# A change to a kernel

A Trainium2 kernel in Tile. Each change is traced through the code before it is run; then its result is given, and at the end why.

## The inputs

From the reference program:

~~~python
kernel_name = 'mk_conv_preact_d2_conv_nhwc256_1cafa3'
def setup_inputs(seed: int = 0):
    np.random.seed(seed)
    _w = jnp.asarray
    def _rec_inputs():
        import jax
        import jax.numpy as jnp
        _gk = jax.random.key(seed)
        x = -0.0003929 + 0.9999 * jax.random.normal(jax.random.fold_in(_gk, 1), (16, 64, 64, 256), jnp.float32)
        return x
    x = _rec_inputs()
    def _L0_conv_setup():
        import jax, jax.numpy as jnp
        import numpy as np
        HEADS = 8
        DIM_HEAD = 32
        SCALE = DIM_HEAD ** (-0.5)
        key = jax.random.key(seed)
        k1, k2, k3 = jax.random.split(key, 3)
        B, H, W, C = (16, 64, 64, 256)
        hidden = HEADS * DIM_HEAD
        x = jax.random.normal(k1, (B, H, W, C), dtype=jnp.float32)
        w_qkv = jax.random.normal(k2, (C, 3 * hidden), dtype=jnp.float32) * (1.0 / np.sqrt(C))
        w_out = jax.random.normal(k3, (hidden, C), dtype=jnp.float32) * (1.0 / np.sqrt(hidden))
        return {'x': x, 'w_qkv': w_qkv, 'w_out': w_out}
    _L0_conv_all = _L0_conv_setup()
    _L0_conv_in = {k: v for k, v in _L0_conv_all.items() if k in ('w_qkv', 'w_out', )}
    del _L0_conv_all
    def _L1_conv_setup():
        import jax, jax.numpy as jnp
        import numpy as np
        KSZ = 7
        HEADS, HS = (8, 32)
        F = HEADS * HS
        def _unfold(x, k):
            p = (k - 1) // 2
            B, H, W, C = x.shape
            xp = jnp.pad(x, ((0, 0), (p, p), (p, p), (0, 0)))
            pats = [xp[:, i:i + H, j:j + W, :] for i in range(k) for j in range(k)]
            return jnp.stack(pats, axis=-1)
        key = jax.random.key(seed)
        ks = jax.random.split(key, 8)
        B, H, W, C = (2, 64, 64, 256)
        s = 1.0 / np.sqrt(C).astype(np.float32)
        return {'x': jax.random.normal(ks[0], (B, H, W, C), jnp.float32), 'Wq': jax.random.normal(ks[1], (C, F), jnp.float32) * s, 'bq': jnp.zeros((F,), jnp.float32), 'Wk': jax.random.normal(ks[2], (C, F), jnp.float32) * s, 'bk': jnp.zeros((F,), jnp.float32), 'Wv': jax.random.normal(ks[3], (C, F), jnp.float32) * s, 'bv': jnp.zeros((F,), jnp.float32), 'emb0': jax.random.normal(ks[4], (F // 2, KSZ, 1), jnp.float32), 'emb1': jax.random.normal(ks[5], (F // 2, 1, KSZ), jnp.float32)}
    _L1_conv_all = _L1_conv_setup()
    _L1_conv_in = {k: v for k, v in _L1_conv_all.items() if k in ('Wq', 'bq', 'Wk', 'bk', 'Wv', 'bv', 'emb0', 'emb1', )}
    del _L1_conv_all
    return {
        "x": x,
        "L0_conv_w_qkv": _L0_conv_in["w_qkv"],
        "L0_conv_w_out": _L0_conv_in["w_out"],
        "L1_conv_Wq": _L1_conv_in["Wq"],
        "L1_conv_bq": _L1_conv_in["bq"],
        "L1_conv_Wk": _L1_conv_in["Wk"],
        "L1_conv_bk": _L1_conv_in["bk"],
        "L1_conv_Wv": _L1_conv_in["Wv"],
        "L1_conv_bv": _L1_conv_in["bv"],
        "L1_conv_emb0": _L1_conv_in["emb0"],
        "L1_conv_emb1": _L1_conv_in["emb1"],
    }
~~~

## The kernel

This version passes the check below. Parts that the changes do not touch are left out, as marked.

~~~python
from contextlib import ExitStack
import numpy as np
import concourse.bass as bass
import concourse.tile as tile
from concourse import mybir
from concourse._compat import with_exitstack
from concourse.masks import make_identity
F32 = mybir.dt.float32
BF16 = mybir.dt.bfloat16
I32 = mybir.dt.int32
AF = mybir.ActivationFunctionType
ALU = mybir.AluOpType
AX = mybir.AxisListType
PSUM = bass.MemoryType.PSUM
DRAM = bass.MemoryType.DRAM
P = 128
W = 64
C = 256
HEADS, HD = 8, 32
NS = 8
NT = W * W
KS, PAD = 7, 3
WP = 72
NB = WP // 8
WIN = 8 + 2 * PAD
NCH = WIN // 2 * WIN
RING = 16
SLOTS = 2 * RING + KS - 1
BIG = 1e30
SCALE = HD**-0.5
ORDERED = {mybir.EngineType.PE, mybir.EngineType.Activation, mybir.EngineType.DVE, mybir.EngineType.SP}
SEQUENCE = ((0, 1), (0, 2), (0, 3), (0, 0), (1, 2), (1, 3), (1, 0), (1, 1))
KEYED = (2, 3, 4, 5, 6, 7, 1, 0)
ORDER = (6, 7, 0, 1, 2, 3, 4, 5)
EDGE = (5, 3)
LATE = ((), (0, 1, 2), (3, 4, 5), (), (6, 7, 8))
SUMS = ((0, 18), (18, 42), (42, 64))
AHEAD = {3: (("k", 0, 2), ("k", 0, 3)), 4: (("k", 0, 4),), 5: (("q", 0, 1, 0),), 6: (("q", 0, 1, 1),), 7: (("k", 0, 5),)}
JOBS = {
# ... lines 40 to 66 left out
STORED = ((3,), (4, 5), (6, 7), (1, 2, 0), (5,), (6, 7), (0, 1), (2, 3, 4))
RELOADED = {20: (5,), 23: (6,), 27: (0,), 28: (1,), 30: (2, 4), 31: (3,)}
MEASURED = {24: (5,), 27: (6,), 28: (7,), 29: (0,), 30: (1,), 32: (2, 4), 33: (3,)}
FIRST, LAST = 0, 1
def placements():
    plan = {}
    for n, job in JOBS.items():
        if job[0] == "k" and job[2] == 0:
            parts = ((1, FIRST, 0, (0, 1)), (1, LAST, 1, (2, 3)))
        elif n % 5 == 1 and n < max(JOBS):
            parts = ((1, FIRST, 0, (0, 1, 2, 3)),)
        elif n % 5 == 3:
# ... lines 79 to 83 left out
        for later, when, engine, heads in parts:
            plan.setdefault((n + later, when), []).append((n, engine, heads))
    return plan
PLACED = placements()
def block_order():
    pos = np.arange(NT).reshape(W, W)
    edge = [pos[16 * g : 16 * g + 16, a:e].ravel() for g in range(4) for a, e in ((0, EDGE[0]), (W - EDGE[1], W))]
    inner = [pos[:, 8 * u - PAD : 8 * u - PAD + 8].ravel() for u in range(1, NB - 1)]
    return np.concatenate(edge + inner)
C_GRP, C_DSEL, C_RING, C_STAT, C_HSEL = 0, 128, 352, 384, 512
C_COLS = 768
# ... lines 95 to 101 left out
    for hg in range(2):
# ... lines 103 to 119 left out
class Net:
    def __init__(self, tc, cp, io):
# ... lines 122 to 124 left out
        def tile_of(shape, name):
            return cp.tile(shape, F32, tag=name, name=name)
# ... lines 127 to 142 left out
    def positions(self, psum, spare):
        tc, nc, cp, io = self.tc, self.nc, self.cp, self.io
        self.wpos = cp.tile([P, 2, 2 * 32], F32, tag="wpos", name="wpos")
        self.biases = cp.tile([P, 5], F32, tag="biases", name="biases")
        nc.sync.dma_start(self.biases[:, 0:2], io["bk"].rearrange("(k p) -> p k", p=P), allow_slow_non_contiguous=True)
        nc.sync.dma_start(self.biases[:, 2:4], io["bq"].rearrange("(k p) -> p k", p=P), allow_slow_non_contiguous=True)
        both = spare[:, 0].rearrange("p (a k c) -> p a k c", a=2, k=2)
# ... lines 150 to 158 left out
        for hg in range(2):
            for h in range(4):
                rows = slice(32 * h, 32 * h + 32)
                nc.vector.tensor_copy(emb_bd[rows, hg, :KS, h], emb_sb[rows, hg])
            emb = emb_bd[:, hg].rearrange("p a b -> p (a b)")
            pt = psum(f"wqT{hg}")
            for k in range(2):
                nc.tensor.transpose(pt[:, k * P : (k + 1) * P], wq_sb[:, k, hg * P : (hg + 1) * P], self.ident)
            nc.vector.tensor_copy(wqT[:, hg], pt[:, :C])
            for k in range(2):
                pe = psum(f"we{hg}{k}")
                nc.tensor.matmul(pe[:, :32], wqT[:, hg, k * P : (k + 1) * P], emb, start=True, stop=True)
                nc.vector.tensor_copy(self.wpos[:, k, 32 * hg : 32 * hg + 32], pe[:, :32])
            pb = psum(f"be{hg}")
            nc.tensor.matmul(pb[:32, :1], emb, self.biases[:, 2 + hg : 3 + hg], start=True, stop=True)
            for a in range(2):
                p0 = 64 * a + 32 * hg
                nc.vector.tensor_copy(self.biases[p0 : p0 + 32, 4:5], pb[:32, :1])
    def residues(self, psum):
        tc, nc, cp, io, ident = self.tc, self.nc, self.cp, self.io, self.ident
        cpk = io["cpk"]
        def tile_of(shape, name):
            return cp.tile(shape, F32, tag=name, name=name)
# ... lines 182 to 194 left out
        with tc.tile_pool(name="setup", bufs=1) as sp:
            wq_sb = sp.tile([P, 2, C], F32, tag="wq", name="wq_sb")
            nc.sync.dma_start(wq_sb, io["wq"].rearrange("(k p) f -> p k f", p=P))
            bq_sb = sp.tile([P, 2], F32, tag="bq", name="bq_sb")
            nc.sync.dma_start(bq_sb, io["bq"].rearrange("(k p) -> p k", p=P), allow_slow_non_contiguous=True)
            csel = sp.tile([P, C_STAT - C_DSEL], F32, tag="csel", name="csel")
            nc.sync.dma_start(csel, cpk[:, C_DSEL:C_STAT])
            hsel = sp.tile([P, 2, P], F32, tag="hsel", name="hsel")
            nc.sync.dma_start(hsel.rearrange("p a b -> p (a b)"), cpk[:, C_HSEL:C_COLS])
            emb_sb = sp.tile([P, 2, KS], F32, tag="emb", name="emb_sb")
            nc.sync.dma_start(emb_sb[:, 0], io["emb0"].rearrange("p a b -> p (a b)"))
            nc.sync.dma_start(emb_sb[:, 1], io["emb1"].rearrange("p a b -> p (a b)"))
            emb_bd = sp.tile([P, 2, 4, KS], F32, tag="embbd", name="emb_bd")
            nc.gpsimd.memset(emb_bd, 0.0)
            bqs = sp.tile([P, 2, 2], F32, tag="bqs", name="bqs")
            nc.gpsimd.memset(bqs, 0.0)
            wqT = sp.tile([P, 2, C], F32, tag="wqT", name="wqT")
            for hg in range(2):
                for h in range(4):
                    rows = slice(32 * h, 32 * h + 32)
                    nc.vector.tensor_copy(emb_bd[rows, hg, h], emb_sb[rows, hg])
                    d0 = 64 * (h % 2)
                    nc.vector.tensor_copy(bqs[d0 : d0 + 32, hg, h // 2 : h // 2 + 1], bq_sb[rows, hg : hg + 1])
                pt = psum(f"wqT{hg}")
                for k in range(2):
                    nc.tensor.transpose(pt[:, k * P : (k + 1) * P], wq_sb[:, k, hg * P : (hg + 1) * P], ident)
# ... lines 221 to 228 left out
                for k in range(2):
                    pe = psum(f"we{hg}{k}")
                    nc.tensor.matmul(
                        pe[:, : 4 * KS],
# ... lines 233 to 242 left out
                for pl in range(2):
                    sel = sp.tile([P, P], F32, tag="sel", name=f"sel{hg}{pl}")
                    nc.vector.tensor_scalar(sel, hsel[:, pl], bq_sb[:, hg : hg + 1], None, ALU.mult)
                    pb = psum(f"be{hg}{pl}")
                    nc.tensor.matmul(pb[:, :KS], sel, emb_sb[:, hg], start=True, stop=True)
                    be = sp.tile([P, KS], F32, tag="be", name=f"be{hg}{pl}_sb")
                    nc.vector.tensor_copy(be, pb[:, :KS])
                    prod = sp.tile([P, RING, KS], F32, tag="prod", name=f"prod{hg}{pl}")
# ... lines 251 to 256 left out
                    red = sp.tile([P, RING], F32, tag="red", name=f"red{hg}{pl}")
# ... lines 258 to 265 left out
                    )
    def group_stats(self, stats, eps, small, psum, name):
        result = []
        for _ in self.group_steps(stats, eps, small, psum, name, result):
            pass
        return result
    def group_steps(self, stats, eps, small, psum, name, result):
        nc = self.nc
        mv = small.tile([P, 2, 2], F32, tag="mv", name=f"mv{name}")
# ... lines 275 to 277 left out
        rhs = small.tile([P, 2, 1], F32, tag="gn1", name=f"gn1{name}")
# ... lines 279 to 282 left out
        mean = small.tile([P, 2], F32, tag="gnm", name=f"gnm{name}")
        nc.vector.tensor_copy(mean, pm[:, 0:2])
        d = small.tile([P, 2], F32, tag="gnd", name=f"gnd{name}")
# ... lines 286 to 291 left out
        ve = small.tile([P, 2], F32, tag="gnv", name=f"gnv{name}")
        nc.vector.tensor_scalar(ve, pv[:, 0:2], eps, None, ALU.add)
        rstd = small.tile([P, 2], F32, tag="gnr", name=f"gnr{name}")
        nc.gpsimd.tensor_tensor(rstd, ve, self.neghalf.to_broadcast([P, 2]), ALU.pow)
        result += [mean, rstd]
    def half_steps(self, stats, k, eps, small, psum, name, mean, rstd):
        nc = self.nc
        mv = small.tile([P, 2], F32, tag=f"hmv{k}", bufs=1, name=f"hmv{name}_{k}")
# ... lines 300 to 302 left out
        d = small.tile([P, 1], F32, tag=f"hd{k}", bufs=1, name=f"hd{name}_{k}")
# ... lines 304 to 306 left out
        psum = yield
        nc.tensor.matmul(psum[:, 0:1], self.grp, d, start=True, stop=True)
        ve = small.tile([P, 1], F32, tag=f"hve{k}", bufs=1, name=f"hve{name}_{k}")
        nc.vector.tensor_scalar(ve, psum[:, 0:1], eps, None, ALU.add)
        nc.gpsimd.tensor_tensor(rstd[:, k : k + 1], ve, self.neghalf, ALU.pow)
        yield
    def normalise(self, dst, src, mean, rstd, k):
        self.nc.vector.tensor_scalar(dst, src, mean[:, k : k + 1], rstd[:, k : k + 1], ALU.subtract, ALU.mult)
    def spread(self, mean, psum, small, name):
        nc = self.nc
        pmu = psum(f"pmu{name}")
        for k in range(2):
            nc.tensor.transpose(pmu[:, k * P : (k + 1) * P], mean[:, k : k + 1].to_broadcast([P, P]), self.ident)
        mu = small.tile([P, C], F32, tag="mu", bufs=1, name=f"mu{name}")
        nc.vector.tensor_copy(mu, pmu[:, :C])
        return mu
    def output_weights(self, cc, rstd, psum, cT, w2, name):
        nc = self.nc
        pct = psum(f"pct{name}")
        for hg in range(2):
# ... lines 327 to 334 left out
        for hg in range(2):
# ... lines 336 to 344 left out
        for hg in range(2):
            nc.vector.tensor_tensor(self.ctx_bd[hg], pxs[hg][:, :P], self.blockdiag, ALU.mult)
        for hg in range(2):
            pw = psum(f"pw{name}_{hg}")
            nc.tensor.matmul(pw[:, :C], self.ctx_bd[hg], self.wout_sb[:, hg], start=True, stop=True)
            nc.vector.tensor_scalar(w2[:, hg], pw[:, :C], SCALE, None, ALU.mult)
    def residue(self, hg, r, small, name):
# ... lines 352 to 357 left out
        comb = small.tile([P, 2, RING], F32, tag="comb", name=f"comb{name}")
# ... lines 359 to 365 left out
    def values(self, s, xn, pv, v4):
        nc = self.nc
        pv = pv.rearrange("p a (t c) -> p (a t) c", c=C)
        for t in range(4):
            n0 = s * 512 + t * P
            for k in range(2):
                nc.tensor.matmul(pv[:, t], xn[:, k, n0 : n0 + P], self.wv_sb[:, k], start=(k == 0), stop=(k == 1))
        v4 = v4.rearrange("p (t c) -> p t c", c=C)
        nc.vector.tensor_tensor(v4, pv, self.bv_sb.unsqueeze(1).to_broadcast([P, 4, C]), ALU.add)
        return v4
def attention_fast(tc, io, ok):
    nc = tc.nc
    with ExitStack() as ctx:
        cp = ctx.enter_context(tc.tile_pool(name="cp", bufs=1))
        ps = ctx.enter_context(tc.tile_pool(name="ps", bufs=1, space=PSUM))
        double = [ps.tile([P, 2, 512], F32, tag=f"pd{i}", name=f"pd{i}") for i in range(2)]
        single = [ps.tile([P, 512], F32, tag=f"ps{i}", name=f"ps{i}") for i in range(4)]
        turn = [0]
        def psum2():
            turn[0] += 1
            return double[turn[0] % 2]
        def bank(name):
            return psum2()[:, 0]
        xc, xt, out, vpad, pos = io["xc"], io["xt"], io["out"], io["vpad"], io["pos"]
        B = xc.shape[0]
        img = [[cp.tile([P, NT], F32, tag=f"img{k}{i}", name=f"img{k}{i}") for i in range(2)] for k in range(2)]
        for j in range(4):
            for k in range(2):
                for t in ORDER[2 * j : 2 * j + 2]:
                    sl = slice(t * 512, (t + 1) * 512)
                    nc.sync.dma_start(img[k][0][:, sl], xc[0, :, k, sl])
        n = Net(tc, cp, io)
        qq = cp.tile([P, 2, NT], F32, tag="qq", name="qq")
        kaug = [cp.tile([P, NB, WP, 8], F32, tag=f"kaug{i}", name=f"kaug{i}") for i in range(2)]
        w2 = cp.tile([P, 2, C], F32, tag="w2", name="w2")
        wpos = cp.tile([P, 2, 64], F32, tag="wposn", name="wposn")
        wq, wv = (cp.tile([P, 2, C], F32, tag=f"w{i}n", name=f"w{i}n") for i in "qv")
        wk = w2
        bias = cp.tile([P, 5], F32, tag="bias", name="bias")
        bv = cp.tile([P, C], F32, tag="bvn", name="bvn")
        ones = cp.tile([P, HD], F32, tag="ones", name="ones")
        nc.gpsimd.memset(ones, 1.0)
        nb = cp.tile([P, P], BF16, tag="nb", name="nb")
        nc.gpsimd.memset(nb, -BIG / 32)
        bits = cp.tile([P, 2], BF16, tag="bits", name="bits")
        for i in range(2):
            nc.gpsimd.memset(bits[:, i : i + 1], float(i))
        tops = cp.tile([P, 32], F32, tag="tops", name="tops")
        others = cp.tile([P, 32], F32, tag="others", name="others")
        nc.gpsimd.memset(tops, 0.0)
        nc.gpsimd.memset(others, 0.0)
        work = ctx.enter_context(tc.tile_pool(name="work", bufs=7))
        tail = ctx.enter_context(tc.tile_pool(name="tail", bufs=1))
        vbuf = [cp.tile([P, 2 * NB * P], F32, tag=f"vbuf{i}", name=f"vbuf{i}") for i in range(2)]
        qx = cp.tile([P, 2, 1024], F32, tag="qx", name="qx")
        turns = [cp.tile([P, 384], F32, tag=f"turn{i}", name=f"turn{i}") for i in range(2)]
        small = ctx.enter_context(tc.tile_pool(name="small", bufs=2))
        def work_tile(name):
            return work.tile([P, 1024], F32, tag="work", name=name)
        def watch(total, x, w):
            nc.gpsimd.tensor_tensor(total[:, :w], total[:, :w], x, ALU.add)
        def strip(s):
            return slice(s * 512, (s + 1) * 512)
        def halves(b):
            return [img[0][0], img[1][b % 2]], [img[0][1], img[1][1 - b % 2]]
        windows = [v.rearrange("p (c j d) -> p c j d", j=2, d=P) for v in vbuf]
        def tokens_of(q):
            return vbuf[q % 2][:, : 8 * (C + 1)].rearrange("p (t c) -> p t c", c=C + 1)
        def load_tokens(b, q, t0=0, t1=8):
            t = tokens_of(q)
            nc.gpsimd.memset(t[:, t0:t1, C : C + 1], 1.0)
            nc.sync.dma_start(t[:, t0:t1, :C], xt[b, q, :, t0:t1])
        def strip_stats(st, x, k, s):
            nc.vector.bn_stats(st[:, k, s], x[k][:, strip(s)])
        def stats_tile(name):
            return small.tile([P, 2, NS, 6], F32, tag="st", bufs=1, name=name)
        def normalise(xn, x, mean, rstd, s):
            for k in range(2):
                n.normalise(xn[k][:, strip(s)], x[k][:, strip(s)], mean, rstd, k)
        def pieces(s):
            if s:
                yield s, 0, 8, 8 * s - PAD, lambda a: a.rearrange("p (r w) -> p r w", w=8)
                return
            for u, p0, m, n0, w in ((0, PAD, EDGE[0], 0, 0), (NB - 1, 0, EDGE[1], 16 * EDGE[0], W - EDGE[1])):
                def view(a, m=m, n0=n0):
                    part = a.rearrange("p (g n) -> p g n", g=4)[:, :, n0 : n0 + 16 * m]
                    return part.rearrange("p g (r w) -> p g r w", w=m)
                yield u, p0, m, w, view
        def by_rows(a, like):
            return a.rearrange("p (g r) w -> p g r w", g=4) if len(like.shape) == 4 else a
        def fill_rings():
            for d in pos:
                part = d[RING : 2 * RING].rearrange("s h r w -> (s h) (r w)")
                nc.sync.dma_start(part, qq[:W, 0])
# ... lines 460 to 474 left out
        def layer0(b, x, xn, mean, rstd, ready, midway=None):
            mu = None
            pc, other = single[:2], single[2:]
            eq = {}
            qv = qq.rearrange("p g (h n) -> p (g h) n", h=4)
            def first(p):
                return ORDER[p // 2] * 512 + (p % 2) * 2 * P
            def queries_keys(p):
                ps = psum2()
                for t in range(2):
                    n0 = first(p) + t * P
                    for k in range(2):
                        nc.tensor.matmul(
# ... lines 488 to 492 left out
                z = small.tile([P, 2, HEADS], F32, tag="qz", name=f"qz{b}_{p}")
                nc.vector.tensor_reduce(z, q4, AX.X, ALU.add)
                r = small.tile([P, 2, HEADS], F32, tag="qr", name=f"qr{b}_{p}")
# ... lines 496 to 500 left out
            def context(p, groups=(0, 1)):
                for t in range(2):
                    for hg in groups:
                        nc.tensor.matmul(
                            pc[hg][:, : C + 1],
                            eq[p][:, t, C + hg * P : C + (hg + 1) * P],
                            tokens_of(p // 4)[:, 2 * (p % 4) + t],
                            start=(p == 0 and t == 0),
                            stop=(p == 15 and t == 1),
                        )
            def turned(p):
                e = eq[p]
                for t in range(2):
                    T = 2 * p + t
                    nc.vector.transpose(qv[:, :, HD * T : HD * T + HD], e[:, t, :C].rearrange("p (h d) -> p h d", d=HD))
            for p in range(16 + 1):
                if p < 16:
                    if p % 2 == 0 and p // 2 + 1 < NS and p // 2 + 1 >= ready:
                        normalise(xn, x, mean, rstd, ORDER[p // 2 + 1])
                    eq[p] = queries_keys(p)
                    if p < 3:
                        yield
                if p == 1:
                    mu = n.spread(mean, lambda name: other[1], small, f"{b}")
                if 1 <= p <= 16:
                    context(p - 1, (0,) if p >= 15 else (0, 1))
# ... lines 527 to 529 left out
                if 2 <= p < 16:
                    turned(p - 2)
                if p == 9 and midway:
                    fill()
            context(14, (1,))
            context(15, (1,))
            r = small.tile([P, 2, 1], F32, tag="krz", name=f"krz{b}")
            z = small.tile([P, 2, 1], F32, tag="kz", name=f"kz{b}")
            cc = work_tile(f"cc{b}")[:, : 2 * C].rearrange("p (a c) -> p a c", c=C)
            ct = work_tile(f"ct{b}")
            cT, ch = ct[:, :512].rearrange("p (a c) -> p a c", c=P), ct[:, 512:768]
            flipped = other[0], double[0][:, 0]
            products = other[1], other[0]
            def centred(hg):
                nc.vector.reciprocal(r[:, hg], pc[hg][:, C : C + 1])
                nc.vector.scalar_tensor_tensor(cc[:, hg], pc[hg][:, :C], r[:, hg], mu, ALU.mult, ALU.subtract)
            def flip(hg):
                for k in range(2):
                    nc.tensor.transpose(flipped[hg][:, k * P : (k + 1) * P], cc[:, hg, k * P : (k + 1) * P], n.ident)
            def scaled(hg):
                for k in range(2):
                    nc.vector.tensor_scalar(
                        cT[:, 2 * k + hg], flipped[hg][:, k * P : (k + 1) * P], rstd[:, k : k + 1], None, ALU.mult
                    )
            def valued(hg):
                for k in range(2):
                    for h in range(4):
                        rows = slice(HD * h, HD * h + HD)
                        nc.tensor.matmul(
                            products[hg][rows, :P].rearrange("p (a d) -> p a d", a=4),
                            n.wqkv_sb[:, k, 2 * C + hg * P + HD * h : 2 * C + hg * P + HD * h + HD],
                            cT[:, 2 * k + hg, rows].unsqueeze(1).to_broadcast([P, 4, HD]),
                            start=(k == 0),
                            stop=(k == 1),
                        )
            def weights(hg):
                for h in range(4):
                    rows = slice(HD * h, HD * h + HD)
                    nc.tensor.matmul(
                        double[h // 2][:, h % 2, hg * C : (hg + 1) * C],
                        ch[rows, hg * P : (hg + 1) * P],
                        n.wout_sb[rows, hg],
                        start=True,
                        stop=True,
                    )
# ... lines 575 to 581 left out
            nc.vector.tensor_scalar(ch[:, :P], products[0][:, :P], SCALE, None, ALU.mult)
            valued(1)
            weights(0)
            nc.vector.tensor_scalar(ch[:, P:], products[1][:, :P], SCALE, None, ALU.mult)
            for hg in range(2):
                nc.vector.tensor_copy(z[:, hg], pc[hg][:, C : C + 1])
            weights(1)
            w4 = vbuf[0][:, : 8 * C].rearrange("p (h g c) -> p h g c", h=4, g=2)
            for h in range(2):
                nc.vector.tensor_copy(w4[:, h].rearrange("p g c -> p (g c)"), double[0][:, h])
            nc.scalar.copy(w4[:, 2:4].rearrange("p h g c -> p h (g c)"), double[1])
            turned(14)
            turned(15)
            watch(tops, r.rearrange("p a b -> p (a b)"), 2)
            watch(others, z.rearrange("p a b -> p (a b)"), 2)
            st = stats_tile(f"st1_{b}")
            mean1, rstd1 = (small.tile([P, 2], F32, tag=f"h{i}", name=f"h{i}_{b}") for i in ("mean", "rstd"))
            spare = single[3], double[1][:, 1]
            steps = [n.half_steps(st, k, 1e-5, small, spare[k], f"1_{b}", mean1, rstd1) for k in range(2)]
            for co in range(2):
                for i in range(NS // 2):
                    s0 = ORDER[2 * i]
                    if i == 1 and not co and midway:
                        midway()
                    py = [double[a // 2][:, a % 2, : 2 * P] if i % 2 else single[a][:, : 2 * P] for a in range(4)]
                    for h in range(4):
                        if co and h == 2 and i == 1:
                            next(steps[0])
                        if co and h == 2 and i == 2:
                            steps[0].send(spare[1])
                        for hg in range(2):
                            for a in range(4):
                                rows = slice(HD * a, HD * a + HD)
                                nc.tensor.matmul(
                                    py[a],
                                    w4[rows, h, hg, co * P : (co + 1) * P],
                                    qv[rows, 4 * hg + h, 8 * HD * i : 8 * HD * (i + 1)],
                                    start=(h == 0 and hg == 0),
                                    stop=(h == 3 and hg == 1),
                                )
                    if co and i == 3:
                        scale(wpos, n.wpos, rstd1, (0,))
                        scale(wv, wv, rstd1, (0,))
                    xv = x[co][:, s0 * 512 : (s0 + 2) * 512].rearrange("p (t a n) -> p a t n", a=4, n=HD)
                    if i % 2:
                        for a in (0, 2):
                            part = double[a // 2][:, :, : 2 * P].rearrange("p a (t n) -> p a t n", n=HD)
                            nc.vector.tensor_tensor(xv[:, a : a + 2], part, xv[:, a : a + 2], ALU.add)
                    else:
                        for a in range(4):
                            nc.vector.tensor_tensor(xv[:, a], py[a].rearrange("p (t n) -> p t n", n=HD), xv[:, a], ALU.add)
                    for s in (s0, s0 + 1):
                        strip_stats(st, x, co, s)
                next(steps[co])
            return mean1, rstd1, steps[1]
        def load_weights(to, name):
            nc.sync.dma_start(to, io[name].rearrange("(k p) f -> p k f", p=P))
            if name == "wv":
                nc.sync.dma_start(bv, io["bv"].partition_broadcast(P))
        def scale(to, w, rstd, halves=(0, 1)):
            for k in halves:
                nc.vector.tensor_scalar(to[:, k], w[:, k], rstd[:, k : k + 1], None, ALU.mult)
        def fold_bias(mean, folded, psum):
            for i, weights in folded:
                for a in range(2 if i == 4 else 1):
                    rows = slice(64 * a, 64 * a + 64) if i == 4 else slice(0, P)
                    for k in range(2):
                        w = weights[:, k] if i == 4 else weights[:, k, P * (i % 2) : P * (i % 2) + P]
                        nc.tensor.matmul(psum[rows, i : i + 1], w, mean[:, k : k + 1], start=(k == 0), stop=(k == 1))
            span = slice(folded[0][0], folded[-1][0] + 1)
            nc.vector.tensor_tensor(bias[:, span], n.biases[:, span], psum[:, span], ALU.subtract)
        def evacuate(i, dst, src, bias):
            if i:
                nc.scalar.activation(dst, src, AF.Identity, bias=bias)
            else:
                nc.vector.tensor_scalar(dst, src, bias, None, ALU.add)
        def placed(a, hg):
            return a.rearrange("p (r w) -> p r w", w=W) if hg == 0 else a.rearrange("p (w r) -> p r w", r=W)
        def positional_products(i, x, pair, halves):
            for k in halves:
                for a in range(2):
                    nc.tensor.matmul(
                        single[i][64 * a : 64 * a + 64],
                        wpos[:, k],
                        x[k][:, strip(pair[a])],
                        start=(k == 0),
                        stop=(k == 1),
                    )
        def positional(i, pair):
            for a in range(2):
                for hg in range(2):
                    rows = slice(64 * a + 32 * hg, 64 * a + 32 * hg + 32)
                    image = placed(qq[32 * hg : 32 * hg + 32, 0], hg)
                    for _, _, m, w, view in pieces(pair[a]):
                        src = view(single[i][rows])
                        evacuate(1, by_rows(image[:, :, w : w + m], src), src, bias[rows, 4:5])
        def store_rings():
            slot = 4 * W * W
            for hg in range(2):
                for a in range(4):
                    for o, r in ((RING, 0), (0, RING - KS + 1)):
                        row = pos[hg][o + r, 0, RING * a + r]
                        dst = bass.AP(row.tensor, row.offset, [[W * W, 4 * KS], [slot + W, RING - r], [1, W]])
                        src = qq[32 * hg : 32 * hg + 4 * KS, 0, W * (RING * a + r) : W * RING * (a + 1)]
                        (nc.scalar if hg else nc.sync).dma_start(dst, src)
        def dynamic_ring(hg, to, h, w0, m):
            src = pos[hg][RING : 2 * RING, h, w0 : w0 + m].rearrange("s r w -> s (r w)")
            p0 = 64 * (h % 2) + 32 + RING * hg
            nc.sync.dma_start(to[p0 : p0 + RING, h // 2], src)
        def static_rows(to, p0, r0, r1):
            source = io["ring"][:, W * r0 : W * r1].unsqueeze(1).to_broadcast([RING, to.shape[1], W * (r1 - r0)])
            nc.sync.dma_start(to[p0 : p0 + RING], source)
        def load_rings(r0, r1):
            to = qq[:, :, W * r0 : W * r1]
            static_rows(to[:, :1], 32 + RING, r0, r1)
            for h in range(4):
                dynamic_ring(0, to, h, r0, r1 - r0)
        def load_extra():
            for h in range(4):
                dynamic_ring(1, qx, h, 32, 16)
        def load_quarters(t0, t1):
            to = qq[:, :, 1024 * t0 : 1024 * t1]
            for t in range(t0, t1):
                for ab in range(2):
                    static_rows(qq[:, :, 1024 * t : 1024 * (t + 1)], 64 * ab + 32, 16 * t, 16 * t + 16)
            for h in range(4):
                dynamic_ring(1, to, h, 16 * t0, 16 * (t1 - t0))
        def values_products(s, x, to, i, halves):
            pi = to.rearrange("p (t c) -> p t c", c=C)
            for k in halves:
                for t in range(2):
                    n0 = s * 512 + (2 * i + t) * P
                    nc.tensor.matmul(
                        pi[:, t], x[k][:, n0 : n0 + P], wv[:, k], start=(k == 0 and t == 0), stop=(k == 1 and t == 1)
                    )
        def values(b, s, x, pv):
# ... lines 718 to 733 left out
        def job_products(job, x, to):
# ... lines 735 to 748 left out
                            def part(src, s=s % NS, view=view, a=a - w, e=e - w):
                                src = view(src[:, strip(s)])
                                if s == 0:
                                    return src[:, 2 * half : 2 * half + 2, :, a:e]
                                return src[:, 32 * half : 32 * half + 32, a:e]
                            parts.append((dst, part))
            for k in range(2):
                for i, (dst, part) in enumerate(parts):
                    nc.tensor.matmul(
                        dst,
                        (wq if what == "q" else wk)[:, k, hg * P : (hg + 1) * P],
                        part(x[k]),
                        start=(k == 0 and i == 0),
                        stop=(k == 1 and i == len(parts) - 1),
                    )
        def place_job(job, ps, engine, heads=range(4)):
            what, hg = job[:2]
            for h in heads:
                rows = slice(h * HD, (h + 1) * HD)
                d0 = 64 * (h % 2)
                column = bias[rows, 2 * (what == "q") + hg : 2 * (what == "q") + hg + 1]
# ... lines 770 to 775 left out
                t, half = job[2:]
                r = slice(32 * half, 32 * half + 32)
                if hg == 0:
                    src = ps[rows].rearrange("p (r w) -> p r w", w=16)
# ... lines 780 to 784 left out
        def quarter(t):
            return qx if t == SEQUENCE[4][1] else qq[:, :, 1024 * t : 1024 * (t + 1)]
        def load_window(b, k, c0, c1):
            hg, t = SEQUENCE[k]
            v = vpad[b % 2]
            m = c1 - c0
            vw = windows[k % 2]
            for j in range(2):
                for e, u in enumerate((2 * t + 2 * j, 2 * t + 1)):
                    row = v[u, 8 * c0, 0, hg * P : (hg + 1) * P]
                    src = bass.AP(row.tensor, row.offset, [[C, 64], [64 * C, m], [1, P]])
                    nc.sync.dma_start(vw[64 * e : 64 * e + 64, c0:c1, j], src)
        def local_attention(b, x, y, after_scores, read, beside, between, stored):
            outs, zs = single[:2], single[2]
            def span(c):
                return max(8 * c - 2 * PAD, 0), min(8 * c + 8, W)
            def blank(hg, pair):
                for i in range(2):
                    for e in range(2):
                        rows = slice(64 * i, 64 * i + 64)
                        to = pair[64 * e : 64 * e + 64, i]
                        if hg == 0:
                            to = to.rearrange("p (a w) -> p a w", w=16)[:, :, 8 - 8 * e : 10 - 8 * e]
                        else:
                            to = to.rearrange("p (a n) -> p a n", a=2)[:, :, 128 - 128 * e : 160 - 128 * e]
                        one = bits[rows, 1:].to_broadcast([64, 64])
                        nc.tensor.matmul(to, nb[rows, :64], one, start=True, stop=True)
            def scores(k, c):
                hg, t = SEQUENCE[k]
                ps = psum2()
                if k % 4 == 0 and c < 2:
                    blank(hg, ps)
                lo, hi = span(c)
                m = 16 * (hi - lo)
                for pl in range(2):
                    for e, u, w0, w1 in ((0, 2 * t, 0, 8), (1, 2 * t + 1, 2, 16), (0, 2 * t + 2, 10, 16)):
                        for ab in range(2):
                            rows = slice(64 * ab, 64 * ab + 64)
                            if hg == 0:
                                q = qq[rows, pl].rearrange("p (a c) -> p a c", c=W)
# ... lines 825 to 847 left out
            def rows_of(hg, c, e, r0, r1):
                lo, hi = span(c)
                e = e.rearrange("p a n -> p (a n)")
                if hg == 0:
                    e = e.rearrange("p (h n) -> p h n", h=4)
                    return e[:, :, 16 * (r0 - lo) : 16 * (r1 - lo)]
                return e.rearrange("p (x r) -> p x r", r=hi - lo)[:, :, r0 - lo : r1 - lo]
            def both_chunks(hg, c, e, before):
                r0 = 8 * c - 2 * PAD
                part = rows_of(hg, c, e, r0, 8 * c)
                nc.vector.tensor_tensor(part, part, rows_of(hg, c - 1, before, r0, 8 * c), ALU.add)
# ... lines 859 to 871 left out
            def place(step, when):
                for n, engine, heads in PLACED.get((step, when), ()):
                    place_job(JOBS[n], single[job_bank(n)], engine, heads)
            def weighted(k, c, e):
                if c == 0:
                    for a, to in enumerate(outs):
                        rows = slice(64 * a, 64 * a + 64)
                        nc.tensor.matmul(to, nb[rows], bits[rows, :1].to_broadcast([64, 512]), start=True, stop=False)
                for j in range(2):
                    for h in range(4):
                        v = windows[k % 2][:, c, j, h * HD : (h + 1) * HD]
                        products(SEQUENCE[k][0], outs[j], j, h, c, e, *span(c), v, start=False, stop=(c == NB - 1))
            def sums_of(a):
                r0, r1 = SUMS[a]
                return zs[:, : 16 * (r1 - r0)]
# ... lines 887 to 904 left out
            def reciprocals(k, a, rc):
                r0, r1 = SUMS[a]
                n0, m = r0 // 2, (r1 - r0) // 2
                to = turns[(3 * k + a) % 2][:, : HD * m]
                nc.vector.transpose(to, sums_of(a))
                z = to.rearrange("p (a c) -> p a c", c=HD)[:, :, 0]
                nc.vector.reciprocal(rc[:, n0 : n0 + m], z)
                watch(others, z, m)
# ... lines 913 to 940 left out
            for step in range(len(groups) + 2):
# ... lines 942 to 950 left out
                if held:
# ... lines 952 to 954 left out
                    if g == 4:
                        rs[k] = [tail.tile([P, 1024], F32, tag=f"tail{i}", name=f"r{b}_{k}_{i}") for i in range(2)]
# ... lines 957 to 976 left out
                if late:
                    k, g, es = late
                    if g == 0:
                        rc = small.tile([P, 32], F32, tag="rc", name=f"rc{b}_{k}")
# ... lines 981 to 989 left out
        def job_bank(step):
            return 2 + step % 5 % 2
        with tc.manual_schedule(engines=ORDERED):
# ... lines 993 to 1010 left out
            def midway():
                next(positions, None)
                for ab in range(2):
                    static_rows(qx, 64 * ab + 32, 32, 48)
                wm = small.tile([P, 2], F32, tag="wm", name="wm")
                nc.vector.tensor_reduce(wm[:, 0:1], wv.rearrange("p a b -> p (a b)"), AX.X, ALU.max, apply_absolute_value=True)
                nc.vector.tensor_reduce(wm[:, 1:2], bv, AX.X, ALU.max, apply_absolute_value=True)
                nc.vector.tensor_scalar(wm, wm, 1e27, None, ALU.mult)
                watch(others, wm, 2)
            load_weights(wv, "wv")
            load_weights(wq, "wq")
            def completed(steps):
                while True:
                    try:
                        next(steps)
                    except StopIteration as end:
                        return end.value
# ... lines 1028 to 1084 left out
                def stored(k):
                    leaving.extend((5 * k + 9, SEQUENCE[k][0], s) for s in STORED[k])
                def send(step):
                    if leaving and leaving[0][0] <= step:
                        _, hg, s = leaving.pop(0)
                        nc.sync.dma_start(out[b, :, hg, strip(s)], y[hg][:, strip(s)])
                def after_scores(step):
                    if step == 19:
                        load_quarters(3, 4)
                def read(k, g):
                    if g not in (1, 2, 4):
                        return
                    i = g // 2
                    if k < 6:
                        load_window(b, k + 2, 3 * i, 3 * i + 3)
                    elif more:
                        load_tokens(b + 1, k - 6, *((0, 3), (3, 5), (5, 8))[i])
# ... lines 1102 to 1128 left out
                def beside(step):
                    nonlocal lower, steps
                    if more and step == 34:
                        steps = n.group_steps(st, 1e-5, small, lambda name: single[3], f"0_{b + 1}", gn)
                    if more and 34 <= step < 37:
                        next(steps, None)
                    if more and step == 39:
                        lower = layer0(b + 1, x_next, xn_next, *gn, 2)
                    if more and step >= 39:
                        next(lower)
# ... lines 1139 to 1141 left out
            m = small.tile([P, 4], F32, tag="range", name="range")
# ... lines 1143 to 1148 left out
            worst = small.tile([1, 1], F32, tag="worst", name="worst")
            nc.vector.tensor_reduce(worst, pm[:1, :P], AX.X, ALU.add)
            nc.vector.tensor_scalar(ok, worst, 1e30, None, ALU.is_le)
def attention_general(tc, io):
    nc = tc.nc
    with ExitStack() as ctx:
        cp = ctx.enter_context(tc.tile_pool(name="gcp", bufs=1))
        ps2 = ctx.enter_context(tc.tile_pool(name="gps2", bufs=2, space=PSUM))
        ps1 = ctx.enter_context(tc.tile_pool(name="gps1", bufs=2, space=PSUM))
        pso = ctx.enter_context(tc.tile_pool(name="gpso", bufs=2, space=PSUM))
        def psum2(name):
            return ps2.tile([P, 2, 512], F32, tag="ps2", name=name)
        def psum1(name):
            return ps1.tile([P, 512], F32, tag="ps1", name=name)
        def psum_o(name):
            return pso.tile([P, 512], F32, tag="pso", name=name)
        n = Net(tc, cp, io)
        n.residues(psum1)
        kaug = [cp.tile([P, WP, WP], F32, tag=f"kaug{i}", name=f"kaug{i}") for i in range(2)]
# ... lines 1168 to 1172 left out
        with tc.tile_pool(name="gzeros", bufs=1) as zp:
            zero = zp.tile([WP, WP * C // 4], F32, tag="zero", name="gzero")
# ... lines 1175 to 1177 left out
        B = xc.shape[0]
        x = cp.tile([P, 2, NT], F32, tag="gx", name="gx")
        xn = cp.tile([P, 2, NT], F32, tag="gxn", name="gxn")
        qk = cp.tile([P, 2, NT], F32, tag="gqk", name="gqk")
        w2 = cp.tile([P, 2, C], F32, tag="gw2", name="gw2")
        work = ctx.enter_context(tc.tile_pool(name="gwork", bufs=4))
        win = ctx.enter_context(tc.tile_pool(name="gwin", bufs=1))
        tok = ctx.enter_context(tc.tile_pool(name="gtok", bufs=1))
        small = ctx.enter_context(tc.tile_pool(name="gsmall", bufs=2))
        def work_tile(name):
            return work.tile([P, 1024], F32, tag="work", name=name)
        def strip(s):
            return slice(s * 512, (s + 1) * 512)
        def group_norm(eps, name):
            st = small.tile([P, 2, NS, 6], F32, tag="st", name=f"gst{name}")
            for s in range(NS):
                for k in range(2):
                    nc.vector.bn_stats(st[:, k, s], x[:, k, strip(s)])
            mean, rstd = n.group_stats(st, eps, small, psum_o, f"g{name}")
            for s in range(NS):
                for k in range(2):
                    n.normalise(xn[:, k, strip(s)], x[:, k, strip(s)], mean, rstd, k)
            return mean, rstd
# ... lines 1201 to 1221 left out
        def image(src, tokens, dst):
# ... lines 1223 to 1227 left out
            for hg in range(2):
                kt = qk[:, hg]
                km = small.tile([P, NS], F32, tag="km", name=f"gkm{hg}")
# ... lines 1231 to 1242 left out
                nm = small.tile([P, 1], F32, tag="knm", name=f"gknm{hg}")
                nc.vector.tensor_reduce(nm, km, AX.X, ALU.max, negate=True)
                z4 = small.tile([P, 4], F32, tag="kz4", name=f"gkz4{hg}")
# ... lines 1246 to 1248 left out
                z = small.tile([P, 1], F32, tag="kz", name=f"gkz{hg}")
                nc.vector.tensor_reduce(z, z4, AX.X, ALU.add)
                r = small.tile([P, 1], F32, tag="krz", name=f"gkrz{hg}")
# ... lines 1252 to 1254 left out
            for s in range(NS):
                xtok = tok.tile([P, 4, C], F32, tag="xtok", name=f"gxtok{s}")
# ... lines 1257 to 1278 left out
            for s in range(NS):
# ... lines 1280 to 1287 left out
                m = small.tile([P, 32], F32, tag="qm", name=f"gqm{s}")
# ... lines 1289 to 1293 left out
                z = small.tile([P, 32], F32, tag="qz", name=f"gqz{s}")
                nc.vector.tensor_reduce(z, qs3, AX.X, ALU.add)
                r = small.tile([P, 32], F32, tag="qr", name=f"gqr{s}")
# ... lines 1297 to 1327 left out
        def local_attention(hg):
# ... lines 1329 to 1377 left out
            for s in range(NS):
                vw = win.tile([NCH, 2, 8, P], F32, tag="vw", name=f"gvw{hg}_{s}")
# ... lines 1380 to 1385 left out
                for t in range(4):
# ... lines 1387 to 1400 left out
                    nm = small.tile([P, 2, 2], F32, tag="nm", name=f"gnm{hg}_{s}_{t}")
                    nc.vector.tensor_reduce(nm, s4, AX.X, ALU.max, negate=True)
                    pr = work_tile(f"gp{hg}_{s}_{t}")
                    z = small.tile([P, 4], F32, tag="zz", name=f"gz{hg}_{s}_{t}")
# ... lines 1405 to 1413 left out
                    r = small.tile([P, 4], F32, tag="rzz", name=f"grz{hg}_{s}_{t}")
# ... lines 1415 to 1441 left out
def attention_kernel(ctx: ExitStack, tc: tile.TileContext, io):
    nc = tc.nc
    dram = ctx.enter_context(tc.tile_pool(name="dram", bufs=1, space=DRAM))
    io["vpad"] = [dram.tile([NB, WP, 8, C], F32, tag=f"vpad{i}", name=f"vpad{i}") for i in range(2)]
    io["pos"] = [dram.tile([SLOTS, 4, W, W], F32, tag=f"pos{i}", name=f"pos{i}") for i in range(2)]
    io["vimg"] = dram.tile([WP, WP, C], F32, tag="vimg", name="vimg")
    flags = ctx.enter_context(tc.tile_pool(name="flags", bufs=1))
    ok = flags.tile([1, 1], I32, tag="ok", name="ok")
    attention_fast(tc, io, ok)
    rv = nc.values_load(ok[0:1, 0:1], min_val=0, max_val=1)
    with tc.If(rv < 1):
        attention_general(tc, io)
_WEIGHTS = {
# ... lines 1455 to 1465 left out
def kernel(**inputs):
# ... lines 1467 to 1470 left out
    B = x.shape[0]
    order = block_order()
    rows = x.reshape(B, NT, C)[:, order]
    tiles = rows.reshape(B, NS, 4, P, C)[:, list(ORDER)].reshape(B, NS // 2, 8, P, C)
# ... lines 1475 to 1481 left out
    io = {
        n: nc.dram_tensor(f"in_{n}", a.shape, mybir.dt.from_np(a.dtype), kind="ExternalInput").ap()
        for n, a in arrays.items()
    }
    io["out"] = nc.dram_tensor("out_0", (B, P, 2, NT), F32, kind="ExternalOutput").ap()
# ... lines 1487 to 1493 left out
~~~

## The check

Each version is built for the chip and then run in the instruction-level simulator with its race detector on. The run must end, and the outputs must be finite and agree with the reference within bounds. A version can fail by a data race, a semaphore race, a deadlock, NaN or inf, wrong values, a read of memory that it has not written, or a refusal by the build. The simulator fills memory that was never written with NaN and refuses most reads of bytes that still belong to an earlier tile. Tile gives a tile its slot at its first write; tiles of one tag take their slots in the order in which the code first writes them, while other ready work may be reordered; a deadlock over slots is found when the kernel is built.

## Change 1, to the kernel above

~~~diff
--- before.py
+++ after.py
@@ -33,6 +33,7 @@
 KEYED = (2, 3, 4, 5, 6, 7, 1, 0)
 ORDER = (6, 7, 0, 1, 2, 3, 4, 5)
 EDGE = (5, 3)
+PARTS = ((0, 0), (1, 0), (0, 1), (1, 1), (2, 0), (3, 0), (2, 1), (3, 1))
 LATE = ((), (0, 1, 2), (3, 4, 5), (), (6, 7, 8))
 SUMS = ((0, 18), (18, 42), (42, 64))
 AHEAD = {3: (("k", 0, 2), ("k", 0, 3)), 4: (("k", 0, 4),), 5: (("q", 0, 1, 0),), 6: (("q", 0, 1, 1),), 7: (("k", 0, 5),)}
@@ -566,7 +567,7 @@
                 for h in range(4):
                     rows = slice(HD * h, HD * h + HD)
                     nc.tensor.matmul(
-                        double[h // 2][:, h % 2, hg * C : (hg + 1) * C],
+                        double[hg][:, h // 2, h % 2 * C : (h % 2 + 1) * C],
                         ch[rows, hg * P : (hg + 1) * P],
                         n.wout_sb[rows, hg],
                         start=True,
@@ -582,14 +583,15 @@
             nc.vector.tensor_scalar(ch[:, :P], products[0][:, :P], SCALE, None, ALU.mult)
             valued(1)
             weights(0)
+            w4 = vbuf[0][:, : 8 * C].rearrange("p (h g c) -> p h g c", h=4, g=2)
+            for i in range(2):
+                nc.scalar.copy(w4[:, 2 * i : 2 * i + 2, 0], double[0][:, i].rearrange("p (h c) -> p h c", h=2))
             nc.vector.tensor_scalar(ch[:, P:], products[1][:, :P], SCALE, None, ALU.mult)
             for hg in range(2):
                 nc.vector.tensor_copy(z[:, hg], pc[hg][:, C : C + 1])
             weights(1)
-            w4 = vbuf[0][:, : 8 * C].rearrange("p (h g c) -> p h g c", h=4, g=2)
-            for h in range(2):
-                nc.vector.tensor_copy(w4[:, h].rearrange("p g c -> p (g c)"), double[0][:, h])
-            nc.scalar.copy(w4[:, 2:4].rearrange("p h g c -> p h (g c)"), double[1])
+            for i in range(2):
+                nc.vector.tensor_copy(w4[:, 2 * i : 2 * i + 2, 1], double[1][:, i].rearrange("p (h c) -> p h c", h=2))
             turned(14)
             turned(15)
             watch(tops, r.rearrange("p a b -> p (a b)"), 2)
@@ -604,21 +606,20 @@
                     if i == 1 and not co and midway:
                         midway()
                     py = [double[a // 2][:, a % 2, : 2 * P] if i % 2 else single[a][:, : 2 * P] for a in range(4)]
-                    for h in range(4):
-                        if co and h == 2 and i == 1:
+                    for j, (h, hg) in enumerate(PARTS):
+                        if co and j == 4 and i == 1:
                             next(steps[0])
-                        if co and h == 2 and i == 2:
+                        if co and j == 4 and i == 2:
                             steps[0].send(spare[1])
-                        for hg in range(2):
-                            for a in range(4):
-                                rows = slice(HD * a, HD * a + HD)
-                                nc.tensor.matmul(
-                                    py[a],
-                                    w4[rows, h, hg, co * P : (co + 1) * P],
-                                    qv[rows, 4 * hg + h, 8 * HD * i : 8 * HD * (i + 1)],
-                                    start=(h == 0 and hg == 0),
-                                    stop=(h == 3 and hg == 1),
-                                )
+                        for a in range(4):
+                            rows = slice(HD * a, HD * a + HD)
+                            nc.tensor.matmul(
+                                py[a],
+                                w4[rows, h, hg, co * P : (co + 1) * P],
+                                qv[rows, 4 * hg + h, 8 * HD * i : 8 * HD * (i + 1)],
+                                start=(j == 0),
+                                stop=(j == 7),
+                            )
                     if co and i == 3:
                         scale(wpos, n.wpos, rstd1, (0,))
                         scale(wv, wv, rstd1, (0,))
@@ -643,11 +644,17 @@
                 nc.vector.tensor_scalar(to[:, k], w[:, k], rstd[:, k : k + 1], None, ALU.mult)
         def fold_bias(mean, folded, psum):
             for i, weights in folded:
-                for a in range(2 if i == 4 else 1):
-                    rows = slice(64 * a, 64 * a + 64) if i == 4 else slice(0, P)
-                    for k in range(2):
-                        w = weights[:, k] if i == 4 else weights[:, k, P * (i % 2) : P * (i % 2) + P]
-                        nc.tensor.matmul(psum[rows, i : i + 1], w, mean[:, k : k + 1], start=(k == 0), stop=(k == 1))
+                first = P * (i % 2) if i < 4 else 0
+                for k in range(2):
+                    for q in range(4):
+                        c0 = first + HD * (q if i < 4 else q % 2)
+                        nc.tensor.matmul(
+                            psum[HD * q : HD * q + HD, i : i + 1],
+                            weights[:, k, c0 : c0 + HD],
+                            mean[:, k : k + 1],
+                            start=(k == 0),
+                            stop=(k == 1),
+                        )
             span = slice(folded[0][0], folded[-1][0] + 1)
             nc.vector.tensor_tensor(bias[:, span], n.biases[:, span], psum[:, span], ALU.subtract)
         def evacuate(i, dst, src, bias):
~~~

### Trace

**Step 1. The hunks in order.**
- Hunk 1: adds `PARTS`, eight (h, hg) pairs.
- Hunk 2, `weights(hg)`: the output moves from `double[h // 2][:, h % 2, hg * C : ...]` to `double[hg][:, h // 2, h % 2 * C : ...]`. It touches the four PSUM banks of `double`.
- Hunk 3: `w4` (a view of `vbuf[0]`) is defined earlier. Two ScalarE copies out of `double[0]` follow `weights(0)`, and two VectorE copies out of `double[1]` follow `weights(1)`. The three old copies go.
- Hunk 4: the (h, hg) loop of the output matmuls follows `PARTS`; `start`, `stop` and the two generator steps key on `j`.
- - Hunk 5, `fold_bias`: each column `i` is now written by four 32-partition outputs, with k outer and q inner.

**Step 2. Does `PARTS` cover every term once?** The pairs are (0,0), (1,0), (0,1), (1,1), (2,0), (3,0), (2,1), (3,1): all eight, none twice. `start=(j == 0)` falls on (0,0), `stop=(j == 7)` on (3,1). For each `py[a]` the first matmul starts the group and seven accumulate. Each `py[a]` has its own bank: `single[a]` for even i, `double[a // 2][:, a % 2]` for odd i. Only the fp32 summation order changes.

**Step 3. Do the generator steps move?** The old `h == 2` fired after 2 × 2 × 4 = 16 matmuls. The new `j == 4` fires after 4 × 4 = 16. At i = 1 `py` lies in `double` and `spare[0]` is `single[3]`; at i = 2 `py` lies in `single` and the bank sent is `double[1][:, 1]`. Neither is an open group's bank, so no written-bits of `py` are cleared. The middle of `half_steps` is left out.

**Step 4. Layout of `w4`.** `weights(0)`, with C = 256:

| h | rows | old output | new output |
|---|---|---|---|
| 0 | 0–31 | `double[0]` bank 0, cols 0–255 | `double[0]` bank 0, cols 0–255 |
| 1 | 32–63 | `double[0]` bank 1, cols 0–255 | `double[0]` bank 0, cols 256–511 |
| 2 | 64–95 | `double[1]` bank 0, cols 0–255 | `double[0]` bank 1, cols 0–255 |
| 3 | 96–127 | `double[1]` bank 1, cols 0–255 | `double[0]` bank 1, cols 256–511 |

`h % 2 * C` parses as (h % 2) · C, so each slice is 256 wide. Copy i = 0 sends bank 0, split as (h=2, c=256), to `w4[:, 0:2, 0]`; i = 1 sends bank 1 to `w4[:, 2:4, 0]`. For hg = 1 the same holds with `double[1]` and `w4[..., 1]`. All 2048 columns of `w4` are written before the loop reads them, each with its own head. ScalarE and VectorE may read fp32 from PSUM. The indices agree.

**Step 5. Which row tiles write which bank?** The operands are `ch[rows, hg * P : (hg + 1) * P]` and `n.wout_sb[rows, hg]` with `rows = slice(HD * h, HD * h + HD)`. K is 32, starting at partition 0, 32, 64, 96. The Trainium skill, "TensorE: Matmul & The Clock Gate", states that the row position comes from the operands' start partition and that such matmuls in distinct row groups run concurrently, starting a few nanoseconds apart. The stationary operand is 128 columns wide, so each output covers all four quadrants.

In the old code a bank received h fixed and hg = 0, 1: one row tile per bank. In the new code bank 0 of `double[0]` receives h = 0 from row tile 0 and, as the next TensorE instruction, h = 1 from row tile 32. Bank 1 receives h = 2 and h = 3 from row tiles 64 and 96. `weights(1)` repeats this on `double[1]`.

Is anything between h = 0 and h = 1? The loop emits them back to back. Both read `ch[:, :P]`, written by the one `tensor_scalar` before `valued(1)`, so h = 1 needs no further wait. The columns are disjoint, so no data dependency links them. Two TensorE instructions under Tile get queue order only, and that order fixes start and end order without preventing overlap. The Trainium skill, "PSUM — Partial Sum Buffer", states that different row tiles cannot access one bank at the same time, that software must synchronise them, and that two such writes into one bank and quadrant raise the collision error at four or more fp32 columns. These write 256 columns. This is a PSUM bank conflict, first at h = 0 and h = 1 of `weights(0)` for b = 0.

The written-bits add nothing: each matmul has `start=True, stop=True`, so h = 1 clears h = 0's bits while its data stays, and nothing accumulates there afterwards.

**Step 6. The early ScalarE copies.** They read `double[0]` after `weights(0)` and write `vbuf[0]`, whose last readers are the `context` matmuls on `tokens_of(2)`. Those are tracked dependencies between engines. `weights(1)` now writes `double[1]` only, so it does not meet ScalarE's banks. `flipped[1]` is `double[0][:, 0]`; its readers `scaled(1)` feed `valued(1)`, which precedes `weights(0)` (the calls sit in left-out lines 575–581). VectorE's neighbours read `products[1]` and `pc[hg]`, all in `single`. The removed copies' ordering of PSUM reads before the i = 1 writes of `py` is carried by the new copies. No fault arises here.

**Step 7. `fold_bias` values.** For i = 1: `first` = 128, c0 = 128, 160, 192, 224 into partitions 0, 32, 64, 96, the same as the old `weights[:, k, 128:256]` onto all partitions. For i = 4: `first` = 0, c0 = 0, 32, 0, 32, so partitions 0–63 and 64–127 each get the 64 columns of `wpos`, within its width of 64. The mapping is unchanged.

**Step 8. `fold_bias` flags.** Four groups are now open at once in one bank. At k = 0, q = 0 to 3 each start. A start clears bits over the bank only in the quadrants written, and each output is exactly one quadrant at 0, 32, 64 or 96, so q = 1 leaves q = 0's bits set. At k = 1 each accumulates. Both operands span 128 partitions from 0, so these are column tiles on disjoint partitions, which may share a bank. Column i is complete before column i + 1 starts, and clearing leaves its data. This hunk holds.

**Step 9. Weighing.** Hunks 1, 3, 4 and 5 keep values and order. No allocation grows and every operand is legal. The one fault is in hunk 2: adjacent matmuls from different row tiles write one bank and the same quadrants with nothing between them, on every schedule, since TensorE keeps program order under `ORDERED`. The values would be right if the writes did not overlap, so the fault should show as a conflict, not as wrong numbers. The remaining doubt is whether the build reports it before the run does. The forecast is a PSUM bank conflict at the second matmul of `weights(0)`.

Verdict before the run: it fails with a data race (chance of passing: 10 in 100).

### Result

The version failed with a data race.

~~~text
PsumBankConflict: PSUM bank conflict (core 0): PE WRITE(pd0_72) and the earlier PE WRITE(pd0_72) both use PSUM bank 0, partitions 0-31, and nothing orders them: the earlier instruction is PE instruction #153 and engine PE is only synchronized with PE instructions through #144. PSUM collision: two Tensor Engine matmuls from different row tiles (stationary operands at SBUF partitions 0 and 32, tiling mode 32x128) write the same PSUM bank quadrant (partitions 0-127 and 0-127) without ordering. The PE array runs different row tiles of one tiling mode concurrently; on trn2 this is NRT error 1004 (PSUM_COLLISION) at 4 or more fp32 columns per matmul and silently wrong sums at 1-2 columns.
Prior Instruction I-628 :  PE Matmult wait:S[DVE_49]>=110 out=[dt.float32@pd0_72_set:[[1024, 128], [1, 256]]] in=[dt.float32@wout_106_set:[[512, 32], [1, 256]], dt.float32@ct0_598_set+512:[[1024, 32], [1, 128]]] start_tensor_calc=True stop_tensor_calc=True tile_size=(32, 128) tile_position=(0, 0) 
Current Instruction I-629 :  PE Matmult out=[dt.float32@pd0_72_set+256:[[1024, 128], [1, 256]]] in=[dt.float32@wout_106_set+16384:[[512, 32], [1, 256]], dt.float32@ct0_598_set+33280:[[1024, 32], [1, 128]]] start_tensor_calc=True stop_tensor_calc=True tile_size=(32, 128) tile_position=(32, 0) 
~~~

## Trying a fix

Step 5 found this fault. I-628 is h = 0, row tile (0, 0), columns 0–255 of `pd0_72`; I-629 is h = 1, tile (32, 0), offset +256. Both use PSUM bank 0, and the earlier, PE #153, is ordered only through #144. One bank per head, with copies gathering `hg` halves, cures it.

~~~diff
--- before.py
+++ after.py
@@ -568,5 +568,5 @@
                     rows = slice(HD * h, HD * h + HD)
                     nc.tensor.matmul(
-                        double[hg][:, h // 2, h % 2 * C : (h % 2 + 1) * C],
+                        double[h // 2][:, h % 2, hg * C : (hg + 1) * C],
                         ch[rows, hg * P : (hg + 1) * P],
                         n.wout_sb[rows, hg],
@@ -586,5 +586,5 @@
             w4 = vbuf[0][:, : 8 * C].rearrange("p (h g c) -> p h g c", h=4, g=2)
             for i in range(2):
-                nc.scalar.copy(w4[:, 2 * i : 2 * i + 2, 0], double[0][:, i].rearrange("p (h c) -> p h c", h=2))
+                nc.scalar.copy(w4[:, 2 * i : 2 * i + 2, 0], double[i][:, :, :C])
             nc.vector.tensor_scalar(ch[:, P:], products[1][:, :P], SCALE, None, ALU.mult)
             for hg in range(2):
@@ -592,5 +592,5 @@
             weights(1)
             for i in range(2):
-                nc.vector.tensor_copy(w4[:, 2 * i : 2 * i + 2, 1], double[1][:, i].rearrange("p (h c) -> p h c", h=2))
+                nc.vector.tensor_copy(w4[:, 2 * i : 2 * i + 2, 1], double[i][:, :, C : 2 * C])
             turned(14)
             turned(15)
~~~

Each bank of `double` again receives one head and hence one row tile, in both `weights` calls. The early ScalarE copies stay. The new risk is that `weights(1)` returns to the banks ScalarE reads; Tile serialises that pair by bank, and no wait cycle arises since the copies need only `weights(0)` and earlier work. Copy shapes are [128, 2, 256] on both sides. A fault hidden later, in `fold_bias`, remains possible but unlikely. Chance of passing: 88 in 100.

The patched version passed the check.

The pass confirms that the patch cures the collision: `weights` writes each bank of `double` from one row tile. `PARTS`, the four-way `fold_bias` and the early ScalarE copies pass with it; the patched version was not run on a chip. It gives up the separation by `hg`: `weights(1)` must wait for ScalarE's reads of the same banks. No other printed place needs mending.

## Why change 1 failed

The rule is in the message and in the Trainium skill, "PSUM — Partial Sum Buffer": different row tiles must not write one bank and quadrant at the same time, and software has to separate them. Before the change the bank followed from `h` alone, so the two `hg` writes into it came from the same row tile.

A chip would be harmed: the same page reports error 1004 at four or more fp32 columns per matmul, and these write 256 (not run on a chip).

The trace in hindsight. Step 5 decided it, and its account of the row tiles and banks holds. The result settles the doubt in step 9: the failure came as a reported bank conflict, not as a refusal by the build.

Steps 2, 7 and 8 agree with the pass of the patched version, which keeps `PARTS` and the four-way `fold_bias`. Step 3 rested on the left-out middle of `half_steps`, and step 6 on the left-out calls of `scaled(1)`; the call of `valued(1)`, which step 6 also places in the left-out lines, is printed. Step 9 says that hunks 1, 3, 4 and 5 keep values and order. That is too broad: hunk 4 changes the order of the fp32 summation, as step 2 states, and hunk 3 moves copies between the two `weights` calls. Neither caused the failure. Step 6's remark that `weights(1)` does not meet ScalarE's banks belongs to the failing layout only. In the patched version they do meet, and Tile's ordering between engines on one bank keeps them apart.

To carry over. When a change re-maps the PSUM outputs of matmuls whose operands span only a slice of the 128 partitions, list the bank and the operand start partition of each matmul. Two different row tiles of one tiling mode must not write the same bank and quadrant without a wait or an explicit drain between them, even in disjoint columns.
